# A change to a kernel

A Trainium2 kernel in Tile. Each change is traced through the code before it is run; then its result is given, and at the end why.

## The inputs

The reference program's inputs, by name, type and shape:

~~~text
L0_attn_input_tensor: float32 [8, 512, 256]
L0_attn_ln_gamma: float32 [256]
L0_attn_ln_beta: float32 [256]
L0_attn_W_in: float32 [256, 1160]
L0_attn_b_in: float32 [1160]
L0_attn_A_log: float32 [8]
L0_attn_D_skip: float32 [8]
L0_attn_dt_bias: float32 [8]
L0_attn_W_out: float32 [512, 256]
L0_attn_b_out: float32 [256]
L0_ffn_Wq: float32 [256, 256]
L0_ffn_bq: float32 [256]
L0_ffn_Wk: float32 [256, 256]
L0_ffn_bk: float32 [256]
L0_ffn_Wv: float32 [256, 256]
L0_ffn_bv: float32 [256]
L0_ffn_Wo: float32 [256, 256]
L0_ffn_bo: float32 [256]
L0_ffn_router_w: float32 [256, 1]
L0_ffn_router_b: float32 [1]
L0_ffn_W1: float32 [4, 256, 1024]
L0_ffn_b1: float32 [4, 1024]
L0_ffn_W2: float32 [4, 1024, 256]
L0_ffn_b2: float32 [4, 256]
L0_ffn_ln1_g: float32 [256]
L0_ffn_ln1_b: float32 [256]
L0_ffn_ln2_g: float32 [256]
L0_ffn_ln2_b: float32 [256]
~~~

## The kernel

This version passes the check below. Parts that the changes do not touch are left out, as marked.

~~~python
from contextlib import ExitStack
import concourse.bass as bass
import concourse.tile as tile
from concourse import mybir
from concourse.masks import make_identity, make_upper_triangular, make_lower_triangular
from concourse._compat import with_exitstack
F32 = mybir.dt.float32
FR = mybir.dt.float32r
BF = mybir.dt.bfloat16
I32 = mybir.dt.int32
AF = mybir.ActivationFunctionType
ALU = mybir.AluOpType
AX = mybir.AxisListType
P = 128
DM = 256
KD = DM // P
BATCH = 8
SEQ = 512
NC = SEQ // P
INNER = 512
STATE = 64
MH = 8
MHD = INNER // MH
PROJ = 2 * INNER + 2 * STATE + MH
AH = 16
AD = DM // AH
SLOT = 32
NG = AH * SLOT // P
GH = P // SLOT
NE = 4
DFF = 1024
NF = DFF // P
EPS = 1e-5
R_GAM = 0
R_BET = 2
R_BQ = 4
R_BK = 6
R_BV = 8
R_BIN = 10
R_ALL = 19
@with_exitstack
def mamba_attention_experts(ctx: ExitStack, tc: tile.TileContext, x, ln_g, ln_b, W_in, b_in, A_log, D_skip, dt_bias, W_out,
# ... lines 43 to 45 left out
    PSUM = bass.MemoryType.PSUM
    cp = ctx.enter_context(tc.tile_pool(name="const", bufs=1))
    small = ctx.enter_context(tc.tile_pool(name="small", bufs=3))
    def const(shape, name, dtype=F32, pool=cp):
        return pool.tile(shape, dtype, tag=name, name=name)
# ... lines 51 to 53 left out
    NT = BATCH * NC + NE - 1
    ystack = ExitStack()
    yp = ystack.enter_context(tc.tile_pool(name="ypool", bufs=1, side="right"))
    Y = [const([P, NC, DM + 1], f"y{b}", pool=yp) for b in range(BATCH)]
    KEY = const([P, BATCH * NC], "KEY")
    ROW = const([P, BATCH * NC], "ROW", I32)
    TE, TE1, TE2, TE3 = (const([1, NT], f"TE{i}", I32) for i in range(4))
    drs = ctx.enter_context(tc.tile_pool(name="d_sorted", bufs=1, space=bass.MemoryType.DRAM))
    SX = drs.tile([NT * P, DM + 1], F32, tag="SX", name="SX")
    def Yx(b):
        return Y[b][:, :, 0:DM]
    ident = const([P, P], "ident")
    make_identity(nc, ident)
    mhalf = const([P, NC], "mhalf")
    nc.gpsimd.memset(mhalf, -0.5)
    col = const([P, R_ALL], "col")
    def bcast(vec, n, name, pool=cp):
        t = const([P, n], name, pool=pool)
        nc.scalar.dma_start(out=t, in_=vec.partition_broadcast(P))
        return t
# ... lines 74 to 78 left out
    def over_tiles(t):
        return t[:, None, :].to_broadcast([P, NC, DM])
    def moments(src, tag):
        st = small.tile([P, NC, 6], F32, tag="bn_st", name=f"st_{tag}")
        mv = small.tile([P, NC, 2], F32, tag="bn_mv", name=f"mv_{tag}")
        for c in range(NC):
            nc.vector.bn_stats(st[:, c, :], src[:, c, :])
            nc.vector.bn_aggr(mv[:, c, :], st[:, c, :])
        ve = small.tile([P, NC], F32, tag="bn_ve", name=f"ve_{tag}")
        nc.vector.tensor_scalar(ve, mv[:, :, 1], EPS, None, ALU.add)
        rstd = small.tile([P, NC], F32, tag="bn_rs", name=f"rs_{tag}")
        nc.gpsimd.tensor_tensor(rstd, ve, mhalf, ALU.pow)
        return mv, rstd
    def normalize(dst, src, tag):
        mv, rstd = moments(src, tag)
        for c in range(NC):
            nc.vector.tensor_scalar(dst[:, c, :], src[:, c, :], mv[:, c, 0:1], rstd[:, c : c + 1], ALU.subtract, ALU.mult)
    MV = const([P, BATCH, NC, 2], "MV")
    RS = const([P, BATCH, NC], "RS")
    R2 = const([P, BATCH, NC], "R2")
    DTL = const([P, BATCH * NC, MH], "DTL")
    DLOG = [drs.tile([2, BATCH * NC * MH, P], F32, tag=f"DLOG{i}", name=f"DLOG{i}") for i in range(2)]
    with ExitStack() as p1:
        ew = p1.enter_context(tc.tile_pool(name="a_ew", bufs=1))
        eone = p1.enter_context(tc.tile_pool(name="a_eone", bufs=1))
        etwo = p1.enter_context(tc.tile_pool(name="a_etwo", bufs=2))
        w0 = p1.enter_context(tc.tile_pool(name="a_w0", bufs=1))
        wp = p1.enter_context(tc.tile_pool(name="a_w", bufs=1))
        one = p1.enter_context(tc.tile_pool(name="a_one", bufs=1))
        two = p1.enter_context(tc.tile_pool(name="a_two", bufs=2))
        three = p1.enter_context(tc.tile_pool(name="a_three", bufs=3))
        dr = p1.enter_context(tc.tile_pool(name="a_dram", bufs=2, space=bass.MemoryType.DRAM))
        ps_a = p1.enter_context(tc.tile_pool(name="ps_a", bufs=3, space=PSUM))
        ps_b = p1.enter_context(tc.tile_pool(name="ps_b", bufs=2, space=PSUM))
        ps_v = p1.enter_context(tc.tile_pool(name="ps_v", bufs=1, space=PSUM))
        ps_m = p1.enter_context(tc.tile_pool(name="ps_m", bufs=2, space=PSUM))
        def bank(pool, name):
            return pool.tile([P, 512], F32, tag="bank", name=name)
        def load_x(b):
            t = etwo.tile([P, NC, DM], F32, tag="x", name=f"x{b}")
            nc.sync.dma_start(out=t, in_=xv[b])
            return t
        first_x = load_x(0)
        def raw_weight(w, name):
            raw = etwo.tile([P, KD, DM], F32, tag="raw", name=f"raw_{name}")
            nc.sync.dma_start(out=raw, in_=w.rearrange("(k p) n -> p k n", p=P))
            return raw
        def split_weight(raw, name, scale=1.0, by_head=False):
            hi = const([P, KD, DM], f"{name}_h", FR, pool=ew)
            lo = const([P, KD, DM], f"{name}_l", FR, pool=ew)
# ... lines 129 to 149 left out
        ps = bank(ps_m, "ps_col")
# ... lines 151 to 166 left out
        bvr = etwo.tile([P, KD, P], F32, tag="raw", name="bvr")
        nc.vector.tensor_copy(bvr, col[:, R_BV : R_BV + KD, None].to_broadcast([P, KD, P]))
        ps = bank(ps_m, "ps_bo")
# ... lines 170 to 172 left out
        dtr = etwo.tile([P, KD, P], F32, tag="raw", name="dtr")
        nc.vector.tensor_copy(dtr, col[:, R_BET : R_BET + KD, None].to_broadcast([P, KD, P]))
        ps = bank(ps_m, "ps_dtb")
# ... lines 176 to 184 left out
        SQ = [[const([P, 8, SEQ], f"sq{i}{hf}", BF, pool=wp if i else w0) for hf in range(2)] for i in range(2)]
        SK = [[const([P, 8, SEQ], f"sk{i}{hf}", BF, pool=wp if i else w0) for hf in range(2)] for i in range(2)]
# ... lines 187 to 191 left out
        zrow = etwo.tile([P, DM + 1], F32, tag="raw", name="zrow")
# ... lines 193 to 200 left out
        def prepare(b):
            st = {}
            def norm():
                x = load_x(b) if b else first_x
                bn = small.tile([P, NC, 6], F32, tag="bn_st", name=f"st_x{b}")
# ... lines 206 to 208 left out
                ve = small.tile([P, NC], F32, tag="bn_ve", name=f"ve_x{b}")
                nc.vector.tensor_scalar(ve, MV[:, b, :, 1], EPS, None, ALU.add)
                nc.gpsimd.tensor_tensor(RS[:, b, :], ve, mhalf, ALU.pow)
                v2 = small.tile([P, NC], F32, tag="bn_v2", name=f"v2_{b}")
# ... lines 213 to 218 left out
                st["x"] = [(eone.tile([P, SEQ], FR, tag=f"xh{k}", name=f"xh{b}_{k}"), eone.tile([P, SEQ], FR, tag=f"xl{k}", name=f"xl{b}_{k}"))
                           for k in range(KD)]
                st["D"] = [dr.tile([3, DM, SEQ], BF, tag=f"D{i}", name=f"D{b}_{i}") for i in range(2)]
            def turn(k):
                ps = bank(ps_m, f"ps_t{b}_{k}")
                for c in range(NC):
                    nc.tensor.transpose(ps[:, c * P : (c + 1) * P], Y[b][:, c, k * P : (k + 1) * P], ident)
                hi, lo = st["x"][k]
                nc.scalar.copy(hi, ps)
                nc.vector.tensor_tensor(lo, ps, hi, ALU.subtract)
                if k == KD - 1:
                    nc.gpsimd.tensor_tensor(Yx(b), Yx(b), over_tiles(bo_bc), ALU.add)
            def project(i, hf):
                wh, wl = (Wq2, Wk2)[i]
                ps = bank(ps_m, f"ps_p{b}_{i}_{hf}")
                n = 0
                for k in range(KD):
                    for w, x in ((wh, 0), (wl, 0), (wh, 1)):
                        nc.tensor.matmul(ps, w[:, k, hf * P : (hf + 1) * P], st["x"][k][x], start=n == 0, stop=n == 3 * KD - 1)
                        n += 1
                r = (R_BQ, R_BK)[i] + hf
                parts = etwo.tile([P, 3, SEQ], BF, tag="qp", name=f"qp{b}_{i}_{hf}")
                rest = etwo.tile([P, SEQ], F32, tag="qr", name=f"qr{b}_{i}_{hf}")
                nc.scalar.activation(parts[:, 0, :], ps, AF.Identity, bias=col[:, r : r + 1])
                nc.vector.scalar_tensor_tensor(rest, ps, col[:, r : r + 1], parts[:, 0, :], ALU.add, ALU.subtract)
                nc.scalar.copy(parts[:, 1, :], rest)
                nc.gpsimd.tensor_tensor(parts[:, 2, :], rest, parts[:, 1, :], ALU.subtract)
                nc.sync.dma_start(out=st["D"][i][:, hf * P : (hf + 1) * P, :].rearrange("x p n -> p x n"), in_=parts)
            def values(cc):
                ps = bank(ps_m, f"ps_v{b}_{cc}")
                for c in range(2):
                    cs = slice((2 * cc + c) * P, (2 * cc + c + 1) * P)
                    n = 0
                    for k in range(KD):
                        for x, w in ((0, 0), (0, 1), (1, 0)):
                            nc.tensor.matmul(ps[:, c * DM : (c + 1) * DM], st["x"][k][x][:, cs], Wv2[w][:, k, :], start=n == 0, stop=n == 3 * KD - 1)
                            n += 1
                nc.scalar.copy(Vw[b % 2][:, 2 * cc : 2 * cc + 2, :, 0:AD], ps.rearrange("p (c h e) -> p c h e", c=2, e=AD))
# ... lines 257 to 269 left out
            def spread(i, hf):
                S = (SQ, SK)[i][b % 2][hf]
                D = st["D"][i][:, hf * P : (hf + 1) * P, :].rearrange("x (e h) n -> x e (h n)", e=AD)
                if i:
                    for r, n in ((0, 3), (3, 2), (5, 1)):
                        nc.sync.dma_start(out=S[16 * r : 16 * (r + n), :, :].rearrange("p h n -> p (h n)"), in_=D[0:n])
                else:
                    for r, n, x in ((0, 3, 0), (3, 2, 1), (5, 1, 2)):
                        src = D[x : x + 1].to_broadcast([n, AD, 8 * SEQ]) if n > 1 else D[x]
                        nc.sync.dma_start(out=S[16 * r : 16 * (r + n), :, :].rearrange("p h n -> p (h n)"), in_=src)
            return {"norm": norm, "turn": turn, "project": project, "values": values, "steps": steps, "spread": spread}
        def maxima(b):
            mx = [two.tile([P, NC, 8], F32, tag=f"mx{hf}", name=f"mx{b}_{hf}") for hf in range(2)]
            def unit(n):
                h, c = n // 4, n % 4
                ps = bank(ps_a, f"sa{b}_{n}")
                nc.tensor.matmul(ps, SQ[b % 2][h // 8][0:96, h % 8, c * P : (c + 1) * P], SK[b % 2][h // 8][0:96, h % 8, :],
                                 start=True, stop=True)
                nc.vector.tensor_reduce(mx[h // 8][:, c, h % 8 : h % 8 + 1], ps, AX.X, ALU.max, negate=True)
            def finish(hf):
                mp = two.tile([P, NC, 3, 8], BF, tag="mp", name=f"mp{b}_{hf}")
                rest = two.tile([P, NC, 8], F32, tag="mr", name=f"mr{b}_{hf}")
# ... lines 292 to 295 left out
                ps = ps_m.tile([P, 2, 512], BF, tag="bank", name=f"ps_mx{b}_{hf}")
                for c in range(NC):
                    nc.tensor.transpose(ps[0:24, 0, c * P : (c + 1) * P], mp[:, c, :, :].rearrange("p x h -> p (x h)"), identb)
                mt = two.tile([24, SEQ], BF, tag="mt", name=f"mt{b}_{hf}")
# ... lines 300 to 302 left out
        def outputs(b):
            st = {"N": dr.tile([GH, 2, AD, NG, SEQ], F32, tag="N", name=f"N{b}"), "R": dr.tile([AH, SEQ], F32, tag="R", name=f"R{b}")}
            def scores(g, c):
                ee = three.tile([P, GH, SEQ], F32, tag="ee", name=f"ee{b}_{g}_{c}")
                steps = []
                for j in range(GH):
                    def one_head(j=j):
                        h = 4 * g + j
                        ps = bank(ps_b, f"sb{b}_{g}_{c}_{j}")
                        nc.tensor.matmul(ps, SK[b % 2][h // 8][0:99, h % 8, c * P : (c + 1) * P], SQ[b % 2][h // 8][0:99, h % 8, :],
                                         start=True, stop=True)
                        nc.scalar.activation(ee[:, j, :], ps, AF.Exp)
                    steps.append(one_head)
                return ee, steps
            def av(g, c, ee):
                if c == 0:
                    st["acc"] = bank(ps_v, f"ps_av{b}_{g}")
                acc = st["acc"]
                for j in range(GH):
                    nc.tensor.matmul(acc[j * SLOT : (j + 1) * SLOT, :], Vw[b % 2][:, c, 4 * g + j, :], ee[:, j, :],
                                     start=c == 0, stop=c == NC - 1)
                if c == NC - 1:
                    U = two.tile([P, SEQ], F32, tag="U", name=f"U{b}_{g}")
                    nc.scalar.copy(U, acc)
                    nc.sync.dma_start(out=st["N"].rearrange("j s e g n -> (j s e) g n")[:, g, :], in_=U)
            def divide():
                N, R = st["N"], st["R"]
                st["a"] = one.tile([P, KD, SEQ], F32, tag="at", name=f"at{b}")
                for s in range(2):
                    nc.sync.dma_start(out=st["a"][64 * s : 64 * s + 64, :, :], in_=N[:, 0, :, 2 * s : 2 * s + 2, :])
                den = two.tile([P, 64], F32, tag="den", name=f"den{b}")
                nc.sync.dma_start(out=den, in_=N[:, 1, 0, :, :].rearrange("j g (x n) -> j g x n", x=8))
                nc.vector.reciprocal(den, den)
                nc.sync.dma_start(out=R.rearrange("h (x n) -> (h x) n", x=8), in_=den)
                rb = one.tile([P, KD, SEQ], F32, tag="rb", name=f"rb{b}")
                for s in range(2):
                    for j in range(GH):
                        nc.sync.dma_start(out=rb[64 * s + 16 * j : 64 * s + 16 * j + 16, :, :],
                                          in_=R[4 * j + 2 * s : 4 * j + 2 * s + 2, :].partition_broadcast(16))
                for k in range(KD):
                    nc.gpsimd.tensor_tensor(st["a"][:, k, :], st["a"][:, k, :], rb[:, k, :], ALU.mult)
            def out_proj(cc):
                ps = bank(ps_m, f"ps_wo{b}_{cc}")
                for c in range(2):
                    cs = slice((2 * cc + c) * P, (2 * cc + c + 1) * P)
                    for k in range(KD):
                        nc.tensor.matmul(ps[:, c * DM : (c + 1) * DM], st["a"][:, k, cs], Wo_sb[:, k, :], start=k == 0, stop=k == KD - 1)
                y = Yx(b)[:, 2 * cc : 2 * cc + 2, :]
                nc.vector.tensor_tensor(y, y, ps.rearrange("p (c d) -> p c d", c=2), ALU.add)
            def norm():
                normalize(Yx(b), Yx(b), f"a{b}")
                nc.gpsimd.tensor_tensor(Yx(b), Yx(b), over_tiles(g1_bc), ALU.mult)
                nc.gpsimd.tensor_tensor(Yx(b), Yx(b), over_tiles(b1_bc), ALU.add)
                prod = one.tile([P, DM], F32, tag="prod", name=f"prod{b}")
                for c in range(NC):
                    nc.vector.scalar_tensor_tensor(prod, Yx(b)[:, c, :], 1.0, rw_bc, ALU.mult, ALU.mult,
                                                   accum_out=KEY[:, b * NC + c : b * NC + c + 1])
            return {"scores": scores, "av": av, "divide": divide, "out_proj": out_proj, "norm": norm}
        def decays():
            TM = BATCH * NC * MH
            nc.scalar.activation(A_bc, A_bc, AF.Exp)
            nc.vector.tensor_scalar(A_bc, A_bc, -1.0, None, ALU.mult)
            triU = etwo.tile([P, P], F32, tag="raw", name="triU")
            make_upper_triangular(nc, triU, val=1.0, diag=True)
            nc.gpsimd.memset(triU[0:64, 64:128], 0.0)
            xd = DTL.rearrange("p t h -> p (t h)")
            pair = [etwo.tile([P, NC, TM], F32, tag="x", name=f"decay{i}") for i in range(2)]
            n, e, u, d = (pair[0][:, i, :] for i in range(4))
            m, ln, a = (pair[1][:, i, :] for i in range(3))
            nc.vector.scalar_tensor_tensor(n, xd, -1.0, xd, ALU.mult, ALU.min)
            nc.scalar.activation(e, n, AF.Exp)
            nc.vector.tensor_scalar(u, e, 1.0, None, ALU.add)
# ... lines 375 to 381 left out
            nc.vector.tensor_tensor(ln, ln, e, ALU.mult)
            nc.vector.scalar_tensor_tensor(u, xd, 0.0, ln, ALU.max, ALU.add)
            nc.vector.tensor_tensor(a.rearrange("p (t h) -> p t h", h=MH), u.rearrange("p (t h) -> p t h", h=MH),
                                    A_bc[:, None, :].to_broadcast([P, BATCH * NC, MH]), ALU.mult)
            nc.vector.tensor_scalar(u, u, 1e-38, None, ALU.max)
            nc.scalar.activation(ln, u, AF.Ln)
            parts = [etwo.tile([P, 2, 2, P], FR, tag="qp", name=f"dpart{i}") for i in range(2)]
            for g in range(2):
                gs = slice(g * P, (g + 1) * P)
                ps = bank(ps_m, f"ps_d{g}")
                nc.tensor.matmul(ps[:, 0:P], a[:, gs], triU, start=True, stop=True)
                nc.tensor.transpose(ps[:, P : 2 * P], ln[:, gs], ident)
                own = etwo.tile([P, 2, P], F32, tag="qr", name=f"own{g}")
                nc.vector.tensor_copy(own[:, 0, :], ps[:, 0:P])
                nc.vector.tensor_tensor(own[:, 1, :], ps[:, P : 2 * P], own[:, 0, :], ALU.subtract)
                for i in range(2):
                    nc.scalar.copy(parts[i][:, 0, g, :], own[:, i, :])
                    nc.vector.tensor_tensor(parts[i][:, 1, g, :], own[:, i, :], parts[i][:, 0, g, :], ALU.subtract)
            for i in range(2):
                for x in range(2):
                    nc.sync.dma_start(out=DLOG[i][x].rearrange("(g r) t -> r g t", g=2), in_=parts[i][:, x, :, :].bitcast(F32))
        made = {}
        def part(make, b):
            if (make, b) not in made:
                made[make, b] = make(b)
            return made[make, b]
        NGR = BATCH * NG
        LAG = 3
        todo = {}
        def at(s, f, *args):
            todo.setdefault(max(s, -LAG), []).append(lambda: f(*args))
        for b in range(BATCH):
            s0 = NG * b
            p, o = ({n: (lambda *a, m=m, b=b, n=n: part(m, b)[n](*a)) for n in names} for m, names in (
                (prepare, ("norm", "turn", "project", "values", "steps", "spread")), (outputs, ("divide", "out_proj", "norm"))))
            at(s0 - 8, p["norm"])
            at(s0 - 7, p["turn"], 0)
            at(s0 - 7, p["turn"], 1)
            at(s0 - 7, p["project"], 0, 0)
            at(s0 - 7, p["project"], 1, 0)
            at(s0 - 6, p["spread"], 0, 0)
            at(s0 - 6, p["spread"], 1, 0)
            at(s0 - 6, p["project"], 0, 1)
            at(s0 - 6, p["project"], 1, 1)
            at(s0 - 3, p["values"], 0)
            at(s0 - 4, p["spread"], 0, 1)
# ... lines 428 to 456 left out
    with ExitStack() as pr:
        rp = pr.enter_context(tc.tile_pool(name="route", bufs=1, side="right", reuse_waits="tile"))
        ps_r = pr.enter_context(tc.tile_pool(name="ps_r", bufs=1, space=PSUM, side="right", reuse_waits="tile"))
        N = BATCH * NC
        def rt(shape, name, dtype=F32):
            return const(shape, f"r_{name}", dtype, pool=rp)
# ... lines 463 to 467 left out
        nc.vector.tensor_tensor(up, kf, key, ALU.is_gt)
        nc.vector.tensor_tensor(kf, kf, up, ALU.subtract)
        nc.vector.tensor_copy(ki, kf)
        nc.vector.tensor_scalar(ki, ki, NE - 1, None, ALU.bitwise_and)
# ... lines 472 to 475 left out
        below = rt([P, P], "below")
        make_upper_triangular(nc, below, val=1.0, diag=False)
        ones = rt([P, P], "ones")
        nc.gpsimd.memset(ones, 1.0)
        ps = ps_r.tile([P, 2 * P], F32, tag="rank", name="ps_rank")
        flat = oh.rearrange("p e t -> p (e t)")
        nc.tensor.matmul(ps[:, 0:P], below, flat, start=True, stop=True)
        nc.tensor.matmul(ps[:, P : 2 * P], ones, flat, start=True, stop=True)
        count = rt([P, NE, N], "count")
        nc.vector.tensor_copy(count, ps[:, P : 2 * P].rearrange("p (e t) -> p e t", e=NE))
# ... lines 486 to 500 left out
        row = rt([P, NE, N], "row")
        nc.vector.tensor_tensor(row, cur, count, ALU.subtract)
        nc.vector.tensor_tensor(row, row, ps[:, 0:P].rearrange("p (e t) -> p e t", e=NE), ALU.add)
        nc.vector.scalar_tensor_tensor(row, base[:, 0:NE, None].to_broadcast([P, NE, N]), float(P), row, ALU.mult, ALU.add)
        nc.vector.tensor_tensor(row, row, oh, ALU.mult)
        rowf = rt([P, N], "rowf")
# ... lines 507 to 509 left out
        it, te, ge = rt([1, NT], "it"), rt([1, NT], "te"), rt([1, NT], "ge")
        nc.gpsimd.iota(TE, pattern=[[1, NT]], base=0, channel_multiplier=0)
        nc.vector.tensor_copy(it, TE)
        nc.vector.tensor_scalar(te, it, base[0:1, 1:2], None, ALU.is_ge)
# ... lines 514 to 520 left out
        for b in range(BATCH):
            for c in range(NC):
                t = b * NC + c
                nc.gpsimd.indirect_dma_start(out=SX[:, :], out_offset=bass.IndirectOffsetOnAxis(ap=ROW[:, t : t + 1], axis=0),
                                             in_=Y[b][:, c, :], in_offset=None)
    ystack.close()
    with ExitStack() as p1:
        def sb(name, bufs):
            return p1.enter_context(tc.tile_pool(name=name, bufs=bufs, reuse_waits="tile"))
        def psum(name, bufs):
            return p1.enter_context(tc.tile_pool(name=name, bufs=bufs, space=PSUM, reuse_waits="tile"))
        ew, one, etwo, wp, two, three, five = (sb("b_ew", 1), sb("b_one", 1), sb("b_etwo", 2), sb("b_w", 1), sb("b_two", 2), sb("b_three", 3),
                                               sb("b_five", 5))
        ps_mm, ps_e, ps_g, ps_y, ps_s = psum("ps_mm", 3), psum("ps_e", 2), psum("ps_g", 1), psum("ps_y", 1), psum("ps_s", 1)
        def bank(pool, name):
            return pool.tile([P, 512], F32, tag="bank", name=name)
        NW = PROJ - MH
        NTL = NW // P
        raw = const([P, KD, NW], "W_raw", pool=one)
        nc.sync.dma_start(out=raw, in_=W_in.rearrange("(k p) n -> p k n", p=P)[:, :, 0:NW])
        W_out_sb = const([P, INNER // P, DM], "W_out_sb", pool=wp)
        nc.sync.dma_start(out=W_out_sb, in_=W_out.rearrange("(k p) n -> p k n", p=P))
        ob_bc = bcast(b_out, DM, "ob_bc", wp)
        l2_bc = bcast(ln2_b, DM, "l2_bc", one)
        nc.vector.tensor_tensor(ob_bc, ob_bc, l2_bc, ALU.add)
        Wh, Wl = (const([P, KD, NW], f"W_in_{s}", FR, pool=ew) for s in "hl")
        for k in range(KD):
            g = col[:, R_GAM + k : R_GAM + k + 1]
            nc.scalar.activation(Wh[:, k, :], raw[:, k, :], AF.Copy, scale=g)
            nc.vector.scalar_tensor_tensor(Wl[:, k, :], raw[:, k, :], g, Wh[:, k, :], ALU.mult, ALU.subtract)
        ps = bank(ps_mm, "ps_bias")
        for t in range(NTL):
            for k in range(KD):
                nc.tensor.matmul(ps[:, t : t + 1], raw[:, k, t * P : (t + 1) * P], col[:, R_BET + k : R_BET + k + 1],
                                 start=k == 0, stop=k == KD - 1)
        bias = const([P, NTL], "bias", pool=wp)
        nc.vector.tensor_tensor(bias, ps[:, 0:NTL], col[:, R_BIN : R_BIN + NTL], ALU.add)
        TN = BATCH * NC
        mean, r1 = MV.rearrange("p b c t -> p (b c) t")[:, :, 0], RS.rearrange("p b c -> p (b c)")
        r12, s1, s2 = (const([P, TN], s, pool=wp) for s in ("r12", "s1", "s2"))
        nc.vector.tensor_tensor(r12, r1, R2.rearrange("p b c -> p (b c)"), ALU.mult)
        nc.vector.tensor_scalar(s1, r1, 1.0, None, ALU.add)
        nc.vector.tensor_tensor(s2, r1, mean, ALU.mult)
        KE = 82
        neg = const([64, 64], "neg", pool=one)
        make_lower_triangular(nc, neg, val=-1e30, diag=False)
        d16 = const([P, MH], "d16", pool=one)
        nc.vector.tensor_tensor(d16, ident[:, 64:72], ident[:, 72:80], ALU.add)
        ER = [const([P, MH, 64], f"ER{i}", FR, pool=wp) for i in range(6)]
        sel = const([P, 1], "sel", pool=one)
        nc.vector.tensor_tensor(sel, ident[:, 80:81], ident[:, 81:82], ALU.add)
        LE = [const([P, NC, 2, P], f"LE{i}", FR, pool=wp) for i in range(2)]
        SL = [const([P, NC, 2, STATE], f"SL{i}", pool=wp) for i in range(2)]
        for t in ER:
            nc.vector.tensor_copy(t[64:128], d16[64:128, :, None].to_broadcast([64, MH, 64]))
            nc.vector.tensor_copy(t[0:64], neg[:, None, :].to_broadcast([64, MH, 64]))
        for t in LE:
            nc.vector.tensor_copy(t.rearrange("p c u s -> p (c u s)"), sel.to_broadcast([P, NC * 2 * P]))
            for c in range(NC):
                nc.vector.tensor_copy(t[0:64, c, 0, 0:64], ident[0:64, 0:64])
                nc.vector.tensor_copy(t[0:64, c, 1, 64:128], ident[0:64, 0:64])
        for t in SL:
            for c in range(NC):
                nc.gpsimd.tensor_copy(t[64:128, c, 0, :], ident[64:128, 64:128])
                nc.gpsimd.tensor_copy(t[0:64, c, 1, :], ident[0:64, 0:64])
        D_bc = bcast(D_skip, MH, "D_bc", one)
        dcol = const([P, 4], "dcol", pool=wp)
        for u in range(2):
            nc.vector.tensor_copy(dcol[64 * u : 64 * u + 64, :], D_bc[64 * u : 64 * u + 64, u::2])
        st = {b: {} for b in range(BATCH)}
        def load(b):
            s = st[b]
            xt = etwo.tile([P, NC, DM], F32, tag="x", name=f"x{b}")
            nc.sync.dma_start(out=xt, in_=xv[b])
            s["xh"] = xt
            s["xr"] = etwo.tile([P, NC, DM], F32, tag="xr", name=f"xr{b}")
            for c in range(NC):
                t = b * NC + c
                nc.vector.tensor_scalar(s["xr"][:, c, :], xt[:, c, :], s1[:, t : t + 1], s2[:, t : t + 1], ALU.mult, ALU.subtract)
                nc.vector.tensor_scalar(xt[:, c, :], xt[:, c, :], mean[:, t : t + 1], r12[:, t : t + 1], ALU.subtract, ALU.mult)
            nc.gpsimd.tensor_tensor(s["xr"], s["xr"], over_tiles(ob_bc), ALU.add)
            src = DLOG[1].rearrange("x (t h) s -> x h t s", h=MH)[:, :, b * NC : (b + 1) * NC, :]
            for x in range(2):
                for u in range(2):
                    us = slice(64 * u, 64 * u + 64)
                    nc.sync.dma_start(out=LE[b % 2][64 + 8 * x : 72 + 8 * x, :, u, us].bitcast(F32), in_=src[x, :, :, us])
        def turn(b, k):
            s = st[b]
            ps = bank(ps_mm, f"ps_u{b}_{k}")
            for c in range(NC):
                nc.tensor.transpose(ps[:, c * P : (c + 1) * P], s["xh"][:, c, k * P : (k + 1) * P], ident)
            hi, lo = (one.tile([P, SEQ], FR, tag=f"u{i}{k}", name=f"u{i}{k}_{b}") for i in "hl")
            nc.scalar.copy(hi, ps)
            nc.vector.tensor_tensor(lo, ps, hi, ALU.subtract)
            s["u", k] = hi, lo
        def project(b, t):
            s = st[b]
            ps = bank(ps_mm, f"ps_p{b}_{t}")
            i = 0
            for k in range(KD):
                hi, lo = s["u", k]
                for w, u in ((Wh, hi), (Wl, hi), (Wh, lo)):
                    nc.tensor.matmul(ps, w[:, k, t * P : (t + 1) * P], u, start=i == 0, stop=i == 3 * KD - 1)
                    i += 1
            bc = bias[:, t : t + 1]
            if t < 4:
                if t == 0:
                    s["z"] = etwo.tile([P, 4, SEQ], F32, tag="z", name=f"z{b}")
                nc.scalar.activation(s["z"][:, t, :], ps, AF.Identity, bias=bc)
            elif t < 8:
                if t == 4:
                    s["xs"] = etwo.tile([P, 4, SEQ], F32, tag="xs", name=f"xs{b}")
                nc.scalar.activation(s["xs"][:, t - 4, :], ps, AF.Identity, bias=bc)
            else:
                s["B"], s["C"] = (etwo.tile([STATE, SEQ], F32, tag=f"t{i}", name=f"t{i}_{b}") for i in "BC")
                nc.scalar.activation(s["B"], ps[0:64, :], AF.Identity, bias=bc[0:64])
                nc.scalar.activation(s["C"], ps[64:128, :], AF.Identity, bias=bc[64:128])
        def gate(b):
            z = st[b]["z"].rearrange("p j n -> p (j n)")
            nc.scalar.activation(z, z, AF.Silu)
        def btok(b):
            ps = bank(ps_mm, f"ps_bt{b}")
            for c in range(NC):
                nc.tensor.transpose(ps[:, c * STATE : (c + 1) * STATE], st[b]["B"][:, c * P : (c + 1) * P], ident[0:64, 0:64])
            v = ps[:, 0 : NC * STATE].rearrange("p (c n) -> p c n", n=STATE)
            nc.scalar.copy(SL[b % 2][0:64, :, 0, :], v[0:64])
            nc.scalar.copy(SL[b % 2][64:128, :, 1, :], v[64:128])
        def xtok(b, c):
            s = st[b]
            ps = bank(ps_mm, f"ps_xt{b}_{c}")
            for j in range(4):
                nc.tensor.transpose(ps[:, j * P : (j + 1) * P], s["xs"][:, j, c * P : (c + 1) * P], ident)
            for u in range(2):
                us = slice(64 * u, 64 * u + 64)
                t = s["XH", 2 * c + u] = five.tile([P, INNER], F32, tag="XH", name=f"XH{b}_{c}_{u}")
                nc.scalar.copy(t[us, :], ps[us, :])
            s["xd", c] = two.tile([P, 4, P], F32, tag="xd", name=f"xd{b}_{c}")
            nc.gpsimd.tensor_tensor(s["xd", c], s["xs"][:, :, c * P : (c + 1) * P],
                                    dcol[:, :, None].to_broadcast([P, 4, P]), ALU.mult)
        cnt = [0]
        def decay(b, i):
            s = st[b]
            c, u = i // 2, i % 2
            er = ER[cnt[0] % 6]
            cnt[0] += 1
            t = b * NC + c
            nc.sync.dma_start(out=er[80:82].bitcast(F32), in_=DLOG[0][:, t * MH : (t + 1) * MH, 64 * u : 64 * u + 64])
            ps = bank(ps_e, f"ps_e{b}_{i}")
            nc.tensor.matmul(ps, LE[b % 2][0:KE, c, u, :], er[0:KE].rearrange("p h t -> p (h t)"), start=True, stop=True)
            ed = s["ed", i] = three.tile([P, MH, 64], F32, tag="ed", name=f"ed{b}_{i}")
            nc.scalar.activation(ed.rearrange("p h t -> p (h t)"), ps, AF.Exp)
            if u == 0:
                s["g"] = ps_g.tile([P, 2, 64], F32, tag="g", name=f"ps_g{b}_{c}")
            ts = slice(c * P + 64 * u, c * P + 64 * u + 64)
            for v in range(2):
                w = s["B"][:, ts] if v == u else ident[0:64, 0:64]
                nc.tensor.matmul(s["g"][64 * v : 64 * v + 64, u, :], w, s["C"][:, ts], start=True, stop=True)
            mm = s["m", i] = three.tile([P, MH, 64], F32, tag="m", name=f"m{b}_{i}")
            nc.vector.tensor_tensor(mm, ed, s["g"][:, u, None, :].to_broadcast([P, MH, 64]), ALU.mult)
        def step(b, i):
            s = st[b]
            c, u = i // 2, i % 2
            ks = slice(0, 128) if i else slice(0, 64)
            xh, mm, ed = s["XH", i], s["m", i], s["ed", i]
            if i < 2 * NC - 1:
                xw = two.tile([P, INNER], F32, tag="xw", name=f"xw{b}_{i}")
                nc.vector.tensor_tensor(xw[ks].rearrange("p (h e) -> p h e", e=MHD), xh[ks].rearrange("p (h e) -> p h e", e=MHD),
                                        ed[ks, :, 63:64].to_broadcast([ks.stop, MH, MHD]), ALU.mult)
                ps = ps_s.tile([P, 256], F32, tag="s", name=f"ps_s{b}_{i}")
                for v in range(2):
                    nc.tensor.matmul(ps[64 * v : 64 * v + 64, :], SL[b % 2][ks, c, u, :], xw[ks, 256 * v : 256 * v + 256],
                                     start=True, stop=True)
                nx = s["XH", i + 1]
                hs = slice(64 * u, 64 * u + 64)
                nc.scalar.copy(nx[hs, 0:256], ps[0:64, :])
                nc.vector.tensor_copy(nx[hs, 256:512], ps[64:128, :])
            if u == 0:
                s["y"] = ps_y.tile([P, 4, P], F32, tag="y", name=f"ps_y{b}_{c}")
            for h in range(MH):
                v = h % 2
                nc.tensor.matmul(s["y"][64 * v : 64 * v + 64, h // 2, 64 * u : 64 * u + 64], xh[ks, h * MHD : (h + 1) * MHD],
                                 mm[ks, h, :], start=True, stop=True)
        def outproj(b, c):
            s = st[b]
            y = two.tile([P, 4, P], F32, tag="y", name=f"y{b}_{c}")
            nc.vector.tensor_tensor(y, s["y"], s["xd", c], ALU.add)
            nc.gpsimd.tensor_tensor(y, y, s["z"][:, :, c * P : (c + 1) * P], ALU.mult)
            if c % 2 == 0:
                s["o"] = bank(ps_mm, f"ps_o{b}_{c}")
            o = s["o"][:, (c % 2) * DM : (c % 2 + 1) * DM]
            for k in range(4):
                nc.tensor.matmul(o, y[:, k, :], W_out_sb[:, k, :], start=k == 0, stop=k == 3)
            if c % 2:
                xr = s["xr"][:, c - 1 : c + 1, :]
                nc.vector.tensor_tensor(xr, xr, s["o"].rearrange("p (c d) -> p c d", c=2), ALU.add)
                nc.sync.dma_start(out=ov[b, :, c - 1 : c + 1, :], in_=xr)
        def prep(b):
            ops = [lambda: load(b), lambda: turn(b, 0), lambda: turn(b, 1), lambda: project(b, 8), lambda: btok(b)]
            ops += [lambda t=t: project(b, t) for t in range(4)] + [lambda: gate(b)]
            ops += [lambda t=t: project(b, t) for t in range(4, 8)]
            return ops
        for f in prep(0):
            f()
        for b in range(BATCH):
            nxt = prep(b + 1) if b + 1 < BATCH else []
            xtok(b, 0)
            decay(b, 0)
            for i in range(2 * NC):
                if i % 2 == 0 and i // 2 + 1 < NC:
# ... lines 730 to 737 left out
    with ExitStack() as p2:
        def sb(name, bufs, **kw):
            return p2.enter_context(tc.tile_pool(name=name, bufs=bufs, reuse_waits="tile", **kw))
        wp1, raws, wp1r, wp = sb("e_w1", 1), sb("e_raw", 2), sb("e_w1r", 1, side="right"), sb("e_w", 1)
        two, three, four = sb("e_two", 2), sb("e_three", 3), sb("e_four", 4)
        ps_h, ps_y, ps_t = (sb(n, b, space=PSUM) for n, b in (("ps_h", 4), ("ps_y2", 2), ("ps_t", 2)))
        def bank(pool, name):
            return pool.tile([P, 512], F32, tag="bank", name=name)
        def split_weights(name, view, rows, hi_pool, lo_pool):
            hi = const([P, NE, DFF * KD], f"{name}_h", FR, pool=hi_pool)
            lo = const([P, NE, DFF * KD], f"{name}_l", FR, pool=lo_pool)
            for e in range(NE):
                for i in range(2):
                    raw = raws.tile([P, DFF], F32, tag="raw", name=f"{name}_raw{e}_{i}")
                    r = rows // 2
                    nc.sync.dma_start(out=raw.rearrange("p (k n) -> p k n", k=r), in_=view[e][:, i * r : (i + 1) * r, :])
                    for j in range(2):
                        u, v = slice(512 * j, 512 * (j + 1)), slice(DFF * i + 512 * j, DFF * i + 512 * (j + 1))
                        nc.scalar.copy(hi[:, e, v], raw[:, u])
                        nc.vector.tensor_tensor(lo[:, e, v], raw[:, u], hi[:, e, v], ALU.subtract)
            return [t.rearrange("p e n -> p (e n)") for t in (hi, lo)]
        b1_bc = const([P, NE * DFF], "b1_bc", pool=wp)
        nc.scalar.dma_start(out=b1_bc, in_=b1.rearrange("e n -> (e n)").partition_broadcast(P))
        b2_bc = const([P, NE * DM], "b2_bc", pool=wp)
        nc.scalar.dma_start(out=b2_bc, in_=b2.rearrange("e n -> (e n)").partition_broadcast(P))
        W1s = split_weights("W1", W1.rearrange("e (k p) n -> e p k n", p=P), KD, wp1, wp1r)
        W2s = split_weights("W2", W2.rearrange("e (f p) n -> e p f n", p=P), NF, wp, wp)
        def load(t):
            xs = four.tile([P, DM + 1], F32, tag="xs", name=f"xs{t}")
            nc.sync.dma_start(out=xs, in_=SX[t * P : (t + 1) * P, :])
            ps = bank(ps_t, f"ps_x{t}")
            for k in range(KD):
                nc.tensor.transpose(ps[:, k * P : (k + 1) * P], xs[:, k * P : (k + 1) * P], ident)
            xh = two.tile([P, DM], FR, tag="xh", name=f"xh{t}")
            xl = two.tile([P, DM], FR, tag="xl", name=f"xl{t}")
            nc.scalar.copy(xh, ps[:, 0:DM])
            nc.vector.tensor_tensor(xl, ps[:, 0:DM], xh, ALU.subtract)
            return xs, xh, xl
        def first(t, xs, xh, xl):
            off = nc.tensor.value_load(TE3[0:1, t : t + 1], min_val=0, max_val=(NE - 1) * DFF * KD)
            boff = nc.vector.value_load(TE1[0:1, t : t + 1], min_val=0, max_val=(NE - 1) * DFF)
            h = two.tile([P, DFF], F32, tag="h", name=f"h{t}")
            for n in range(2):
                ps = bank(ps_h, f"ps_h{t}_{n}")
                i = 0
                for k in range(KD):
# ... lines 784 to 789 left out
        def turn(t, h):
            hh = three.tile([P, DFF], FR, tag="hh", name=f"hh{t}")
            hl = three.tile([P, DFF], FR, tag="hl", name=f"hl{t}")
            for n in range(2):
                ps = bank(ps_t, f"ps_ht{t}_{n}")
                for j in range(4):
                    f = 4 * n + j
                    nc.tensor.transpose(ps[:, j * P : (j + 1) * P], h[:, f * P : (f + 1) * P], ident)
                s = slice(n * 512, (n + 1) * 512)
                nc.scalar.activation(hh[:, s], ps, AF.Relu)
                nc.vector.scalar_tensor_tensor(hl[:, s], ps, 0.0, hh[:, s], ALU.max, ALU.subtract)
            return hh, hl
        def second(t, xs, hh, hl, off):
            goff = nc.gpsimd.value_load(TE2[0:1, t : t + 1], min_val=0, max_val=(NE - 1) * DM)
            nc.gpsimd.tensor_tensor(xs[:, 0:DM], xs[:, 0:DM], b2_bc[:, bass.ds(goff, DM)], ALU.add)
            ps = bank(ps_y, f"ps_y{t}")
            i = 0
            for f in range(NF):
                for x, w in ((hh, 0), (hh, 1), (hl, 0)):
                    nc.tensor.matmul(ps[:, 0:DM], x[:, f * P : (f + 1) * P], W2s[w][:, bass.ds(off + f * DM, DM)],
                                     start=i == 0, stop=i == 3 * NF - 1)
                    i += 1
            y = two.tile([P, DM], F32, tag="y", name=f"y{t}")
            nc.vector.tensor_tensor(y, ps[:, 0:DM], xs[:, 0:DM], ALU.add)
            st = small.tile([P, 6], F32, tag="e_st", name=f"st_e{t}")
            mv = small.tile([P, 2], F32, tag="e_mv", name=f"mv_e{t}")
            nc.vector.bn_stats(st, y)
            nc.vector.bn_aggr(mv, st)
            ve = small.tile([P, 1], F32, tag="e_ve", name=f"ve_e{t}")
            nc.vector.tensor_scalar(ve, mv[:, 1:2], EPS, None, ALU.add)
            rs = small.tile([P, 1], F32, tag="e_rs", name=f"rs_e{t}")
            nc.gpsimd.tensor_tensor(rs, ve, mhalf[:, 0:1], ALU.pow)
            nc.vector.tensor_scalar(y, y, mv[:, 0:1], rs, ALU.subtract, ALU.mult)
            nc.gpsimd.tensor_tensor(y, y, g2_bc, ALU.mult)
            nc.gpsimd.indirect_dma_start(out=orow, out_offset=bass.IndirectOffsetOnAxis(ap=xs[:, DM : DM + 1].bitcast(I32), axis=0),
                                         in_=y, in_offset=None, bounds_check=BATCH * SEQ - 1, oob_is_err=False, compute_op=ALU.add)
        xs, xp, hs, off, hp = {}, {}, {}, {}, {}
        def stage1(t):
            if t < NT:
                xs[t], *xp[t] = load(t)
                hs[t], off[t] = first(t, xs[t], *xp[t])
        stage1(0)
        stage1(1)
        hp[0] = turn(0, hs[0])
        for t in range(NT):
            stage1(t + 2)
            if t + 1 < NT:
                hp[t + 1] = turn(t + 1, hs[t + 1])
            second(t, xs[t], *hp[t], off[t])
_INS = ["L0_attn_input_tensor", "L0_attn_ln_gamma", "L0_attn_ln_beta", "L0_attn_W_in", "L0_attn_b_in", "L0_attn_A_log",
        "L0_attn_D_skip", "L0_attn_dt_bias", "L0_attn_W_out", "L0_attn_b_out", "L0_ffn_Wq", "L0_ffn_bq", "L0_ffn_Wk",
        "L0_ffn_bk", "L0_ffn_Wv", "L0_ffn_bv", "L0_ffn_Wo", "L0_ffn_bo", "L0_ffn_router_w", "L0_ffn_router_b", "L0_ffn_W1",
        "L0_ffn_b1", "L0_ffn_W2", "L0_ffn_b2", "L0_ffn_ln1_g", "L0_ffn_ln1_b", "L0_ffn_ln2_g", "L0_ffn_ln2_b"]
_OUTS = [((BATCH, SEQ, DM), "float32")]
def kernel(**inputs):
    import numpy as _np
    import concourse.bacc as _bacc
    from concourse.bass_utils import run_bass_kernel_spmd as _run
    nc = _bacc.Bacc("TRN2", target_bir_lowering=False, num_devices=1)
    arrays, args = {}, []
    for name in _INS:
        a = _np.ascontiguousarray(inputs[name])
        arrays[f"in_{name}_dram"] = a
        args.append(nc.dram_tensor(f"in_{name}_dram", a.shape, mybir.dt.from_np(a.dtype), kind="ExternalInput").ap())
    for i, (shape, dtype) in enumerate(_OUTS):
        dt = mybir.dt.from_np(_np.dtype(dtype))
        args.append(nc.dram_tensor(f"out_{i}_dram", shape, dt, kind="ExternalOutput").ap())
    with tile.TileContext(nc, schedule_with_timeline_sim=True) as tc:
        mamba_attention_experts(tc, *args)
    r = _run(nc, [arrays], core_ids=[0])
# ... lines 860 to 862 left out
~~~

## The check

Each version is built for the chip and then run in the instruction-level simulator with its race detector on. The run must end, and the outputs must be finite and agree with the reference within bounds. A version can fail by a data race, a semaphore race, a deadlock, NaN or inf, wrong values, a read of memory that it has not written, or a refusal by the build. The simulator fills memory that was never written with NaN and refuses most reads of bytes that still belong to an earlier tile. Tile gives a tile its slot at its first write; tiles of one tag take their slots in the order in which the code first writes them, while other ready work may be reordered; a deadlock over slots is found when the kernel is built. The race detector takes semaphore waits and drains, with what follows from them, as order. Queue order serves between TensorE's matmuls and transposes, except in the row-tile case below; on another engine it does not order a compute instruction's write after an earlier compute instruction's read, whatever the distance. It also counts as data races, when nothing orders them, two engines on one PSUM bank and 32-partition quadrant, reads included; two matmuls from different row tiles of one tiling mode into one bank and quadrant; and two Pool instructions in which different Q7 cores both read or both write the same 16 partitions, the cores being counted from each operand's start partition. A wait on an engine's compute instruction covers its earlier compute instructions. Most reads of SBUF or PSUM bytes last written under another tensor's name are refused, padding included.

## Change 1, to the kernel above

~~~diff
--- before.py
+++ after.py
@@ -538,8 +538,9 @@
         NTL = NW // P
         raw = const([P, KD, NW], "W_raw", pool=one)
         nc.sync.dma_start(out=raw, in_=W_in.rearrange("(k p) n -> p k n", p=P)[:, :, 0:NW])
-        W_out_sb = const([P, INNER // P, DM], "W_out_sb", pool=wp)
-        nc.sync.dma_start(out=W_out_sb, in_=W_out.rearrange("(k p) n -> p k n", p=P))
+        Wo_raw = const([P, INNER // P, DM], "Wo_raw", pool=one)
+        nc.sync.dma_start(out=Wo_raw, in_=W_out.rearrange("(k p) n -> p k n", p=P))
+        Woh, Wol = (const([P, INNER // P, DM], f"W_out_{s}", FR, pool=wp) for s in "hl")
         ob_bc = bcast(b_out, DM, "ob_bc", wp)
         l2_bc = bcast(ln2_b, DM, "l2_bc", one)
         nc.vector.tensor_tensor(ob_bc, ob_bc, l2_bc, ALU.add)
@@ -555,6 +556,21 @@
                                  start=k == 0, stop=k == KD - 1)
         bias = const([P, NTL], "bias", pool=wp)
         nc.vector.tensor_tensor(bias, ps[:, 0:NTL], col[:, R_BIN : R_BIN + NTL], ALU.add)
+        nc.vector.tensor_scalar(bias[:, 0:4], bias[:, 0:4], 0.5, None, ALU.mult)
+        for k in range(0, 4, 2):
+            nc.scalar.copy(Woh[:, k : k + 2, :], Wo_raw[:, k : k + 2, :])
+            nc.vector.tensor_tensor(Wol[:, k : k + 2, :], Wo_raw[:, k : k + 2, :], Woh[:, k : k + 2, :], ALU.subtract)
+        bcol = const([P, 4, 2], "bcol", FR, pool=one)
+        nc.vector.tensor_copy(bcol[:, :, 0], bias[:, 4:8])
+        nc.vector.tensor_tensor(bcol[:, :, 1], bias[:, 4:8], bcol[:, :, 0], ALU.subtract)
+        brow = const([2, INNER], "brow", FR, pool=wp)
+        ones2 = const([2, P], "ones2", FR, pool=wp)
+        nc.vector.tensor_copy(ones2, mhalf[0:2, 0:1].to_broadcast([2, P]))
+        nc.vector.tensor_scalar(ones2, ones2, -2.0, None, ALU.mult)
+        ps = bank(ps_mm, "ps_brow")
+        for j in range(4):
+            nc.tensor.transpose(ps[0:2, j * P : (j + 1) * P], bcol[:, j, :].bitcast(F32), ident)
+        nc.vector.tensor_copy(brow, ps[0:2, :])
         TN = BATCH * NC
         mean, r1 = MV.rearrange("p b c t -> p (b c) t")[:, :, 0], RS.rearrange("p b c -> p (b c)")
         r12, s1, s2 = (const([P, TN], s, pool=wp) for s in ("r12", "s1", "s2"))
@@ -584,9 +600,11 @@
                 nc.gpsimd.tensor_copy(t[64:128, c, 0, :], ident[64:128, 64:128])
                 nc.gpsimd.tensor_copy(t[0:64, c, 1, :], ident[0:64, 0:64])
         D_bc = bcast(D_skip, MH, "D_bc", one)
-        dcol = const([P, 4], "dcol", pool=wp)
+        DI = const([P, MH, 64], "DI", pool=wp)
         for u in range(2):
-            nc.vector.tensor_copy(dcol[64 * u : 64 * u + 64, :], D_bc[64 * u : 64 * u + 64, u::2])
+            us = slice(64 * u, 64 * u + 64)
+            for h in range(MH):
+                nc.vector.tensor_scalar(DI[us, h, :], ident[us, us], D_bc[us, h : h + 1], None, ALU.mult)
         st = {b: {} for b in range(BATCH)}
         def load(b):
             s = st[b]
@@ -609,7 +627,7 @@
             ps = bank(ps_mm, f"ps_u{b}_{k}")
             for c in range(NC):
                 nc.tensor.transpose(ps[:, c * P : (c + 1) * P], s["xh"][:, c, k * P : (k + 1) * P], ident)
-            hi, lo = (one.tile([P, SEQ], FR, tag=f"u{i}{k}", name=f"u{i}{k}_{b}") for i in "hl")
+            hi, lo = (etwo.tile([P, SEQ], FR, tag=f"u{i}{k}", name=f"u{i}{k}_{b}") for i in "hl")
             nc.scalar.copy(hi, ps)
             nc.vector.tensor_tensor(lo, ps, hi, ALU.subtract)
             s["u", k] = hi, lo
@@ -626,18 +644,16 @@
             if t < 4:
                 if t == 0:
                     s["z"] = etwo.tile([P, 4, SEQ], F32, tag="z", name=f"z{b}")
-                nc.scalar.activation(s["z"][:, t, :], ps, AF.Identity, bias=bc)
-            elif t < 8:
-                if t == 4:
-                    s["xs"] = etwo.tile([P, 4, SEQ], F32, tag="xs", name=f"xs{b}")
-                nc.scalar.activation(s["xs"][:, t - 4, :], ps, AF.Identity, bias=bc)
+                nc.scalar.activation(s["z"][:, t, :], ps, AF.Identity, bias=bc, scale=0.5)
             else:
                 s["B"], s["C"] = (etwo.tile([STATE, SEQ], F32, tag=f"t{i}", name=f"t{i}_{b}") for i in "BC")
                 nc.scalar.activation(s["B"], ps[0:64, :], AF.Identity, bias=bc[0:64])
                 nc.scalar.activation(s["C"], ps[64:128, :], AF.Identity, bias=bc[64:128])
         def gate(b):
             z = st[b]["z"].rearrange("p j n -> p (j n)")
-            nc.scalar.activation(z, z, AF.Silu)
+            th = one.tile([P, 4 * SEQ], F32, tag="th", name=f"th{b}")
+            nc.scalar.activation(th, z, AF.Tanh)
+            nc.vector.scalar_tensor_tensor(z, th, 1.0, z, ALU.add, ALU.mult)
         def btok(b):
             ps = bank(ps_mm, f"ps_bt{b}")
             for c in range(NC):
@@ -648,15 +664,17 @@
         def xtok(b, c):
             s = st[b]
             ps = bank(ps_mm, f"ps_xt{b}_{c}")
-            for j in range(4):
-                nc.tensor.transpose(ps[:, j * P : (j + 1) * P], s["xs"][:, j, c * P : (c + 1) * P], ident)
+            nc.tensor.matmul(ps, ones2, brow, start=True, stop=False)
+            i = 0
+            for k in range(KD):
+                hi, lo = s["u", k]
+                for u, w in ((hi, Wh), (hi, Wl), (lo, Wh)):
+                    nc.tensor.matmul(ps, u[:, c * P : (c + 1) * P], w[:, k, INNER : 2 * INNER], start=False, stop=i == 3 * KD - 1)
+                    i += 1
             for u in range(2):
                 us = slice(64 * u, 64 * u + 64)
                 t = s["XH", 2 * c + u] = five.tile([P, INNER], F32, tag="XH", name=f"XH{b}_{c}_{u}")
                 nc.scalar.copy(t[us, :], ps[us, :])
-            s["xd", c] = two.tile([P, 4, P], F32, tag="xd", name=f"xd{b}_{c}")
-            nc.gpsimd.tensor_tensor(s["xd", c], s["xs"][:, :, c * P : (c + 1) * P],
-                                    dcol[:, :, None].to_broadcast([P, 4, P]), ALU.mult)
         cnt = [0]
         def decay(b, i):
             s = st[b]
@@ -677,6 +695,8 @@
                 nc.tensor.matmul(s["g"][64 * v : 64 * v + 64, u, :], w, s["C"][:, ts], start=True, stop=True)
             mm = s["m", i] = three.tile([P, MH, 64], F32, tag="m", name=f"m{b}_{i}")
             nc.vector.tensor_tensor(mm, ed, s["g"][:, u, None, :].to_broadcast([P, MH, 64]), ALU.mult)
+            us = slice(64 * u, 64 * u + 64)
+            nc.gpsimd.tensor_tensor(mm[us], mm[us], DI[us], ALU.add)
         def step(b, i):
             s = st[b]
             c, u = i // 2, i % 2
@@ -703,13 +723,18 @@
         def outproj(b, c):
             s = st[b]
             y = two.tile([P, 4, P], F32, tag="y", name=f"y{b}_{c}")
-            nc.vector.tensor_tensor(y, s["y"], s["xd", c], ALU.add)
-            nc.gpsimd.tensor_tensor(y, y, s["z"][:, :, c * P : (c + 1) * P], ALU.mult)
+            nc.vector.tensor_tensor(y, s["y"], s["z"][:, :, c * P : (c + 1) * P], ALU.mult)
+            yh, yl = (two.tile([P, 4, P], FR, tag=f"y{i}", name=f"y{i}{b}_{c}") for i in "hl")
+            nc.scalar.copy(yh, y)
+            nc.gpsimd.tensor_tensor(yl, y, yh, ALU.subtract)
             if c % 2 == 0:
                 s["o"] = bank(ps_mm, f"ps_o{b}_{c}")
             o = s["o"][:, (c % 2) * DM : (c % 2 + 1) * DM]
+            i = 0
             for k in range(4):
-                nc.tensor.matmul(o, y[:, k, :], W_out_sb[:, k, :], start=k == 0, stop=k == 3)
+                for t, w in ((yh, Woh), (yh, Wol), (yl, Woh)):
+                    nc.tensor.matmul(o, t[:, k, :], w[:, k, :], start=i == 0, stop=i == 11)
+                    i += 1
             if c % 2:
                 xr = s["xr"][:, c - 1 : c + 1, :]
                 nc.vector.tensor_tensor(xr, xr, s["o"].rearrange("p (c d) -> p c d", c=2), ALU.add)
@@ -717,7 +742,6 @@
         def prep(b):
             ops = [lambda: load(b), lambda: turn(b, 0), lambda: turn(b, 1), lambda: project(b, 8), lambda: btok(b)]
             ops += [lambda t=t: project(b, t) for t in range(4)] + [lambda: gate(b)]
-            ops += [lambda t=t: project(b, t) for t in range(4, 8)]
             return ops
         for f in prep(0):
             f()
~~~

### Trace

1. Hunks in order.
   - `Wo_raw` (pool `one`) replaces `W_out_sb`. `Woh`, `Wol` are FR tiles in `wp`.
   - After `bias`: columns 0:4 are halved. `Woh/Wol` are filled, and `bcol`, `brow`, `ones2` and a `ps_mm` bank `ps_brow` are added.
   - `dcol` becomes `DI` [P, 8, 64], written in two 64-partition halves.
   - The `turn` tags `uh0..ul1` move from `one` to `etwo`.
   - `project`: z is scaled by 0.5, and the `xs` tiles and branch go.
   - `gate`: Silu becomes Tanh into `th` (pool `one`) plus a Vector op.
   - `xtok`: four transposes become one K=2 and six K=128 matmuls. `xd` goes.
   - `decay`: a Pool add of `DI[us]` into `mm[us]`.
   - `outproj`: multiply from PSUM, split `yh`/`yl`, 12 matmuls per half bank.
   - `prep` loses `project(b, 4..7)`.

2. Setup bytes. `Wo_raw` is written by its DMA before the copies read it. `for k in range(0, 4, 2)` covers 0:2 and 2:4, which is all of `Woh` and `Wol`. Both have FR outputs from Scalar and Vector, like `Wh`/`Wl`.

3. Is any halved bias read where the full one is needed? `bias[:, 0:4]` is read only by `project` t=0..3, with `scale=0.5`: 0.5·ps + 0.5·bias = z/2. `bcol` takes `bias[:, 4:8]`, and t=8 reads column 8. `gate` gives (tanh(z/2)+1)·z/2 = z·sigmoid(z), equal to Silu. Tanh and Exp share a set, according to the Trainium skill's page on ScalarE activation LUTs.

4. Bias row. `bcol[:, j, :]` is [128, 2], so the transpose gives `ps[0:2, j*P:(j+1)*P]`. The dtypes are F32 with `ident` F32. j=0 fills columns 0:128 and j=3 fills 384:512, so `brow` reads only written bytes. The four transposes overwrite and nothing accumulates, so their flags do no harm. `ones2` is -0.5 times -2.0, so 1 on both rows. `ones2.T @ brow` is then hi + lo for each token. K is 2 on both operands, both start at partition 0, and M=128, N=512 fits one bank.

5. `xtok` sums. Does `w[:, k, INNER : 2 * INNER]` match the old channels? t=4..7 were columns 512..1023, the same range. Previously `ps[token, j*128+p]` held channel j*128+p; now `u.T @ w` puts the same channel at the same column. Trips: k=0 has i=0,1,2 and k=1 has i=3,4,5, with `stop` at 5 = 3*KD-1. The start matmul covers all 512 columns and four quadrants, so the later ones add everywhere. The inner loop rebinds `u`, and `for u in range(2)` then sets it anew.

6. Do the K=2 and K=128 matmuls collide as row tiles? Both start at row 0, in different tiling modes, and the check names different row tiles of one mode. `step` already mixes `ks` 0:64 at i=0 with 0:128 at i=1 in the `ps_y` bank. Queue order between TensorE instructions serves here.

7. Lifetime of u. `prep(b+1)` runs `turn` during loop b while `xtok(b, 3)` still has to read u of b. One slot would make the write of u(b+1) wait for reads issued later. The tiles are now in `etwo`, so b and b+1 hold the two slots. `turn(b+2)` comes in loop b+1, after every `xtok(b, c)`. For b=7 there is no `nxt`. `th` has one slot; its next writer waits only for the Vector read issued right behind the Tanh, so no cycle.

8. `DI` against XH. `DI[us, h, :]` is `ident[us, us]` times D[h]. At u=0, partition t column t; at u=1, partition 64+t column t. `XH` i=2c+u carries the tokens in rows `us`, so the product gains D[h]·x at s=t. The old `dcol` row 64u, column j held D[2j+u], matching head h=2j+v in the `ps_y` layout. State rows lie in the other half and are untouched. At i=0, `ks` is 0:64 and the add is on 0:64.

9. Could the Pool add race? It starts at partition 0 or 64, and cores count from the start, so at u=1 core 0 serves 64..79. `m` has three slots: the trip three later has the other u and the other partitions, and the trip six later has the same u and the same cores. `DI` halves are each read from one start only. Between the Vector write, Pool add and PE read, Tile sees three engines on one tile and places waits. Other Pool ops on all 128 partitions (`y`, `yh`, `yl`, `xr`) touch other tiles, which alone does not keep different Q7 cores off the same 16 partitions.

10. Vector neighbours. The skill's VectorE page warns of two SBUF inputs in different quadrants. `th`/`z`, `Wo_raw`/`Woh` and `bias`/`bcol` start at 0; `ident[us]` and `D_bc[us]` share a start. In `outproj` one input is PSUM `s["y"]` and one is `z`. Pool gets only SBUF operands: `mm`, `DI`, `y`, `yh`.

11. `outproj` loop: i runs 0..11, `stop` at 11. For odd c the new `start` clears bits after the even half has finished its 12 matmuls, and its data stays. `y` is [channel, k, token], `w[:, k, :]` is [128, 256], output 256 columns. hi·hi + hi·lo + lo·hi is the same split used for projections. `yl` is FR written by Pool; if Pool stored it unrounded, only the small term's last bits would change.

12. Space, bytes per partition.
   - `one` about 22.9 K, `ew` 18.4 K, `etwo` 57.3 K (x, xr, z, tB/tC, u).
   - `wp` 38.8 K, `two` 16.4 K, `three` 12.3 K, `five` 10.2 K.

   The total is about 176.4 K of roughly 213 K. The permanent constants visible add some kilobytes, leaving tens of thousands free. PSUM stays 3+2+1+1+1 = 8 banks. The range may now reach further into that of the closed `ypool`. Its last readers, the scatters to `SX`, do not depend on this phase, so those waits end.

13. Removed waits. `xs`/`xd` tied Scalar, Pool and Vector only for their own tiles, and no printed line reads them now. The interleaving in the left-out lines may take fixed numbers from `nxt`; the list falls from 14 to 10 and this cannot be checked. The ops `load`, `turn`, `project`, `btok`, `gate` keep their relative order.

14. Weighing. No printed line leads to a fault. The riskiest new access is `xtok(b, 3)` reading `s["u", k]` after `turn(b+1)`; `etwo.tile(... tag=f"u{i}{k}")` closes it with two slots. Next is the half-partition Pool add, where the parity of u over three slots covers only the `m` tiles. The unseen pacing of `nxt` and the K=2 FR matmul leave some doubt. The forecast is a pass.

Verdict before the run: it passes the check (chance of passing: 82 in 100).

### Result

The version passed the check.

## Why change 1 passed

A near version deadlocked:

~~~text
DeadlockException: Deadlock detected!
Tile xr2_7116 (needed by I-7117, InstTensorScalarPtr from kernel.py::617) is waiting for a slot of tag 'xr' of pool 'b_etwo' (bufs=2); all of that tag's slots are held by xr0_6552, xr1_6701.
Tile uh0_1_6720 (needed by I-6722, InstTensorCopy from kernel.py::631) is waiting for a slot of tag 'uh0' of pool 'b_one' (bufs=1); all of that tag's slots are held by uh0_0_6571.
Tile uh1_1_6774 (needed by I-6776, InstTensorCopy from kernel.py::631) is waiting for a slot of tag 'uh1' of pool 'b_one' (bufs=1); all of that tag's slots are held by uh1_0_6580.
[cut]
~~~

From that version to this one:

~~~diff
--- before.py
+++ after.py
@@ -628,5 +628,5 @@
             for c in range(NC):
                 nc.tensor.transpose(ps[:, c * P : (c + 1) * P], s["xh"][:, c, k * P : (k + 1) * P], ident)
-            hi, lo = (one.tile([P, SEQ], FR, tag=f"u{i}{k}", name=f"u{i}{k}_{b}") for i in "hl")
+            hi, lo = (etwo.tile([P, SEQ], FR, tag=f"u{i}{k}", name=f"u{i}{k}_{b}") for i in "hl")
             nc.scalar.copy(hi, ps)
             nc.vector.tensor_tensor(lo, ps, hi, ALU.subtract)
~~~

The easiest break was the lifetime of the split input `u`. In the kernel before the change its last readers were the matmuls of `project(b, t)`, all issued within `prep(b)`, so one slot in pool `one` was enough before `turn(b + 1, k)`. The change makes `xtok(b, c)` read `s["u", k]`, and `xtok` runs through the batch loop while `prep(b + 1)` is being worked in. Two batches of `u` are then live together.

The line that keeps this right is `hi, lo = (etwo.tile([P, SEQ], FR, tag=f"u{i}{k}", ...)`: batches 0 and 1 take the two slots. Batch 2 is first written in loop 1, after the last `xtok(0, c)`.

The near version differs only in writing `one.tile` there. Its message shows `uh0_1_6720` waiting while `uh0_0_6571` holds the only slot, and the same for `uh1`. Likely the cycle closes through `ps_mm`: `ps_u1_0` cannot be freed before its copy into `uh0_1`, and `ps_p1_8` cannot be first written before that copy. A later `xtok(0, c)` takes its bank of the same tag after them in code order, yet must run before `uh0_0` is released. The cut message does not print that part. The wait of `xr2_7116` is likely downstream, since `outproj` of batch 0 has not finished with `xr0_6552`. The deciding rule, slots given at first write in code order, comes from the stated check.

The trace in hindsight. The forecast was right. Step 7 decided it: it named the single slot, the reads issued later and the two slots in `etwo`, which is the near version's fault. Step 13 leaves out TensorE, whose transposes in the old `xtok` also read `xs`. The sums of step 12 recount to 176,392 bytes, the list of step 13 goes from 14 to 10 operations, and the banks come to 8. Step 7's claim that `turn(b+1)` precedes `xtok(b, 3)` rests on the partly left-out interleaving; the near message supports an overlap of batches 0 and 1. Step 13 also rested on those lines. The pass settles, for the build and simulator, the pacing of `nxt`, the K=2 matmul with FR operands and the Pool add on half the partitions. On a chip these are not run.

To carry over. When a change moves the last reader of a tile from a batch's preparation into the loop that interleaves the next batch's preparation, count how many batches of that tag are live at once and compare the count with the pool's `bufs`.
